# A change to a kernel

A Trainium2 kernel in raw Bass. Each change is traced through the code before it is run; then its result is given, and at the end why.

## The inputs

The reference program's inputs, by name, type and shape:

~~~text
x: float32 [4096, 128]
adj: float32 [4096, 4096]
L0_gnn_W_l: float32 [128, 128]
L0_gnn_W_r: float32 [128, 128]
L0_gnn_W_h: float32 [128, 128]
L0_gnn_W_g: float32 [128, 128]
L0_gnn_gamma: float32 [1]
L1_gnn_d_list: float32 [3, 4096]
L1_gnn_weight: float32 [128, 128]
L1_gnn_filt: float32 [3, 4096]
L1_gnn_bias: float32 [128]
~~~

## The kernel

This version passes the check below. Parts that the changes do not touch are left out, as marked.

~~~python
import concourse.bass as bass
from concourse import mybir
from contextlib import ExitStack
def preln_attention_graph_kernel(nc, x, adj, w_l, w_r, w_h, w_g, gamma, d_list, weight, filt, bias, out):
    f32, f32r = mybir.dt.float32, mybir.dt.float32r
    ALU, ACT, AX = mybir.AluOpType, mybir.ActivationFunctionType, mybir.AxisListType
    N, D = x.shape
    P = 128
    SQ = 32
    NQ = P // SQ
    TILES = N // P
    HALF = N // 2
    SEG = HALF // NQ
    HT = TILES // 2
    EPS = 1e-5
    ROWS = 512
    BLOCKS = ROWS // SQ
    CT = ROWS // P
    GC = HALF // ROWS
    UT = 2
    UNITS = HT // UT
    UE = UT * ROWS
    LU = 4
    LOADS = UNITS // LU
    NT, NH, NL = 4, 8, 4
    LOAD_INC = 16 * NQ
    POOL_E = 704
    RT = 4
    RG = HT // RT
    GROUPS = ((0, (0, 1), False),
              (1, (1, 0), True),
              (1, (1,), False),
              (0, (0, 1), True),
              (1, (1, 0), False),
              (0, (0,), False))
    FIRST_VISIT = [GC * sum(len(x[1]) for x in GROUPS[:g]) for g in range(len(GROUPS))]
    QR = 256
    QCH = N // QR
    QT = QR // P
    SG = 1024
    SUNITS = QT * (N // SG)
    PK = 2
    PUNITS = TILES // PK
    NPT = 4
    ctx = ExitStack()
    with ctx:
        def sb(name, shape, dt=f32):
            return ctx.enter_context(nc.sbuf_tensor(name, shape, dt))
        def sem(name):
            return ctx.enter_context(nc.semaphore(name))
        stat_hi = sb("stat_hi", [P, TILES, D], f32r)
        stat_lo = sb("stat_lo", [P, TILES, D], f32r)
# ... lines 53 to 55 left out
        raw = sb("raw", [P, 2 * QT * N])
# ... lines 57 to 62 left out
        xw_hi = keyT_hi.rearrange("p (t d) -> p t d", d=D)
        xw_lo = keyT_lo.rearrange("p (t d) -> p t d", d=D)
        adj_hi = [split[:, i * UE:(i + 1) * UE] for i in range(NH)]
        adj_lo = [split[:, (NH + i) * UE:(NH + i + 1) * UE] for i in range(NL)]
        LE = LU * UE
        adj_in = [raw[:, 0:LE], raw[:, 2 * LE:3 * LE]]
        turned = [raw[:, LE + i * UE:LE + (i + 1) * UE] for i in range(NT)]
        xwT = raw[:, 3 * LE:3 * LE + HALF]
        yT = raw[:, 3 * LE + HALF:3 * LE + 2 * HALF]
# ... lines 72 to 83 left out
        bias_sb = sb("bias_sb", [P, CT, D])
# ... lines 85 to 90 left out
        nmax = sb("nmax", [P, 2, QT])
        rsum = sb("rsum", [P, 2, QT])
        coef = sb("coef", [P, 2, QT])
        uT = sb("uT", [P, ROWS])
        bt_half, btT = uT[:, 0:QR], uT[:, QR:2 * QR]
        hn = sb("hn", [P, CT, D])
        zrow = hn
        h2T = sb("h2T", [P, ROWS])
        outb = sb("outb", [P, CT, D])
        bank = [ctx.enter_context(nc.psum_tensor(f"bank{i}", [P, 2 * 512], f32)) for i in range(4)]
        sco_ps = [bank[0], bank[1]]
        pT_ps = [bank[2][:, 0:512], bank[2][:, 512:1024], bank[3][:, 512:1024]]
        pv_ps = bank[3][:, 0:512]
        q_ps = bank[3][:, 512:512 + QR]
        one = [bank[i // 2][:, 512 * (i % 2):512 * (i % 2) + 512] for i in range(8)]
        acc_ps, dual_ps = bank[0], bank[1]
        row_ps, h2_ps, xw_ps = one[4], one[5], one[6]
        st_ps = [one[7], one[6]]
        x_in = sem("x_in"); resid_in = sem("resid_in"); w_in = sem("w_in")
        ident_set = sem("ident_set"); ident_ok = sem("ident_ok")
        dve_step = sem("dve_step")
        stats_ok = sem("stats_ok"); norm_ok = sem("norm_ok"); srow_ok = sem("srow_ok"); products_ok = sem("products_ok")
        key_hi_ok = sem("key_hi_ok")
        pe_setup = sem("pe_setup")
        var_ok = sem("var_ok"); std_ok = sem("std_ok")
        h_ok = sem("h_ok"); hT_ps = sem("hT_ps"); keyT_done = sem("keyT_done"); stat_done = sem("stat_done")
        q_raw = sem("q_raw"); q_split = sem("q_split"); qh_ok = sem("qh_ok")
        sco_raw = sem("sco_raw"); sco_out = sem("sco_out"); max_ok = sem("max_ok"); exp_ok = sem("exp_ok")
        pT_raw = sem("pT_raw"); pT_hi_ok = sem("pT_hi_ok"); pT_ok = sem("pT_ok"); pv_unit = sem("pv_unit")
        bt_half_ok = sem("bt_half_ok"); bt_ok = sem("bt_ok"); att_raw = sem("att_raw"); att_ok = sem("att_ok")
        adj_loaded = [sem(f"adj_loaded{i}") for i in range(LOADS)]
        adj_turned = sem("adj_turned"); hi_ok = sem("hi_ok"); lo_dve = sem("lo_dve"); lo_pool = sem("lo_pool")
        unit_done = sem("unit_done")
        acc_out = sem("acc_out"); dual_out = sem("dual_out"); rows_raw = sem("rows_raw"); rows_ok = sem("rows_ok")
        var2_ok = sem("var2_ok"); std2_ok = sem("std2_ok"); hn_ok = sem("hn_ok")
        h2_raw = sem("h2_raw"); h2T_ok = sem("h2T_ok"); xw_raw = sem("xw_raw"); xw_out = sem("xw_out")
        y_ok = sem("y_ok"); part_raw = sem("part_raw"); part_ok = sem("part_ok")
        st_raw = sem("st_raw"); z_ok = sem("z_ok"); st_hi = sem("st_hi"); st_lo = sem("st_lo")
        out_ready = sem("out_ready"); stored = sem("stored")
        from_one = {"scalar": (acc_out, dual_out, h2T_ok, xw_out), "vector": (rows_ok, y_ok, part_ok, out_ready),
                    "tensor": (rows_raw, h2_raw, part_raw, xw_raw), "sync": (stored,)}
        def start_counts(eng, name):
            for s in from_one[name]:
                eng.sem_inc(s, 1)
        def wait(eng, s, value):
            if isinstance(value, int) and value <= 0:
                return
            eng.wait_ge(s, value + 1 if any(s is x for xs_ in from_one.values() for x in xs_) else value)
        def passes(eng, chunk, flush):
            last = None
            for g in range(len(GROUPS)):
                chunk(g, 0, last)
                with eng.Fori(1, GC) as k:
                    chunk(g, k, (g, k - 1))
                last = (g, GC - 1)
            flush(last)
        def visit_number(g, k, j):
            return FIRST_VISIT[g] + len(GROUPS[g][1]) * k + j
        def ahead(before, plan, u):
            for pos, step in plan:
                if pos == u:
                    step()
        def at(c, size):
            return slice(c, c + size) if isinstance(c, int) else bass.ds(c, size)
        def stacked(t2d, b):
            return t2d[:, P * b:P * (b + 1)]
        def key_columns(kT, g):
            v = kT.rearrange("p (h q b s) -> p h b q s", h=2, q=NQ, s=SQ)
            return v[:, g // (HT // 4), 4 * (g % (HT // 4)):4 * (g % (HT // 4)) + 4]
        def stacked_rows(yh, q):
            return yh.rearrange("p (b q s) -> p q b s", q=NQ, s=SQ)[:, at(q, 1)].rearrange("p q b s -> p (q b) s")
        def tile_of(t3d, t):
            return t3d[:, t, :] if isinstance(t, int) else t3d[:, bass.ds(t, 1), :].rearrange("p a d -> p (a d)")
        W_LOADS = 5 + 1 + CT + 2 * 2 * NQ
        block = ctx.enter_context(nc.Block())
        @block.sync
        def _(sp):
            start_counts(sp, "sync")
            xq = x.rearrange("(h q b s) d -> h q s b d", h=2, q=NQ, s=SQ)
            for h in range(2):
                for q in range(NQ):
                    sp.dma_start(xs[SQ * q:SQ * (q + 1), HT * h:HT * (h + 1), :], xq[h, q]).then_inc(x_in, 16)
            for t, w in ((wl_sb, w_l), (wr_sb, w_r), (wh_sb, w_h), (wg_sb, w_g), (w1_sb[:, :], weight)):
                sp.dma_start(t, w[:, :]).then_inc(w_in, 16)
            sp.dma_start(gamma_sb[:, :], gamma[None, :].to_broadcast([P, 1])).then_inc(w_in, 16)
            for t in range(CT):
                sp.dma_start(bias_sb[:, t, :], bias[None, :].to_broadcast([P, D])).then_inc(w_in, 16)
            for t, w in ((dl, d_list), (fl, filt)):
                for h in range(2):
                    for q in range(NQ):
                        sp.dma_start(t[HT * h:HT * (h + 1), :, SQ * q:SQ * (q + 1)],
                                     w.rearrange("j (h q b s) -> h q b j s", h=2, q=NQ, s=SQ)[h, q]).then_inc(w_in, 16)
            sp.dma_start(resid[:, :, :], x.rearrange("(t p) d -> p t d", p=P)).then_inc(resid_in, 16)
            av = adj.rearrange("(c a r) (h q l w) -> q h c l r a w", a=BLOCKS, r=SQ, h=2, q=NQ, l=LOADS)
            ov = out.rearrange("(c t p) d -> c p t d", t=CT, p=P)
            def load(g, k, j, l, rows):
                cols = GROUPS[g][1]
                v = visit_number(g, k, j)
                if isinstance(v, int) and v == 0:
                    sp.wait_ge(pT_raw, PUNITS * (QCH - 1 + l))
                else:
                    wait(sp, adj_turned, UNITS * v + LU * l - (LOADS - 1) * LU)
                dst = adj_in[l].rearrange("p (a w) -> p a w", a=BLOCKS)
                for q in reversed(range(NQ)):
                    src = av[q, cols[j], at(rows, 1), l]
                    sp.dma_start(dst[SQ * q:SQ * (q + 1)], src.rearrange("c r a w -> (c r) a w"))\
                      .then_inc(adj_loaded[l], 16)
            def store(g, k):
                n = GC * (g - 4) + k
                wait(sp, out_ready, n + 1)
                sp.dma_start(ov[at(GC * GROUPS[g][0] + k, 1)].rearrange("c p t d -> (c p) t d"), outb[:, :, :])\
                  .then_inc(stored, 16)
            def chunk(g, k, after):
                rows = GC * GROUPS[g][0] + k
                if not isinstance(k, int):
                    rows = sp.snap(rows)
                for j in range(len(GROUPS[g][1])):
                    for l in range(LOADS):
                        load(g, k, j, l, rows)
                if after and after[0] >= 4:
                    store(*after)
            passes(sp, chunk, lambda after: store(*after))
            wait(sp, stored, 16 * 2 * GC)
        @block.gpsimd
        def _(pool):
            nc.gpsimd.memset(eps_sb[:, :], EPS).then_inc(ident_ok, 1)
            nc.gpsimd.memset(ident[:, :], 0.0).then_inc(ident_set, 1)
            pool.wait_ge(ident_set, 1)
            nc.gpsimd.affine_select(out=ident[:, :], in_=ident[:, :], compare_op=ALU.not_equal, fill=1.0,
                                    base=0, pattern=[[-1, P]], channel_multiplier=1).then_inc(ident_ok, 1)
            def chunk(g, k, after):
                for j in range(len(GROUPS[g][1])):
                    for u in range(UNITS):
                        n = UNITS * visit_number(g, k, j) + u
                        wait(pool, hi_ok, n + 1)
                        wait(pool, unit_done, n - NL + 1)
                        nc.gpsimd.tensor_tensor(adj_lo[u % NL][:, 0:POOL_E], turned[u % NT][:, 0:POOL_E],
                                                adj_hi[u % NH][:, 0:POOL_E].bitcast(f32), ALU.subtract)\
                          .then_inc(lo_pool, 1)
            passes(pool, chunk, lambda after: None)
        @block.vector
        def _(dve):
            start_counts(dve, "vector")
            count = [0]
            def link(ins):
                count[0] = count[0] + 1
                ins.then_inc(dve_step, 1)
                dve.wait_ge(dve_step, count[0])
            def mean_and_var(t0, t1):
                m = [mom[:, i, t0:t1] for i in range(6)]
                s = stats[:, t0:t1, :]
                link(nc.vector.tensor_tensor(m[0], s[:, :, 1], s[:, :, 4], ALU.add))
                link(nc.vector.tensor_tensor(m[1], s[:, :, 1], s[:, :, 4], ALU.subtract))
                link(nc.vector.tensor_tensor(m[3], s[:, :, 2], s[:, :, 5], ALU.add))
                link(nc.vector.tensor_scalar(m[2], m[0], 0.5, None, ALU.mult))
                link(nc.vector.scalar_tensor_tensor(m[4], m[1], 0.25, m[1], ALU.mult, ALU.mult))
                return nc.vector.scalar_tensor_tensor(m[5], m[3], 1.0 / D, m[4], ALU.mult, ALU.add)
            dve.wait_ge(x_in, 16 * 2 * NQ)
            with dve.Fori(0, TILES - 3, 4) as t0:
                for t in range(4):
                    nc.vector.bn_stats(tile_of(stats, t0 + t), tile_of(xs, t0 + t)).then_inc(stats_ok, 1)
            dve.wait_ge(stats_ok, TILES)
            mean_and_var(0, TILES).then_inc(var_ok, 1)
            dve.wait_ge(std_ok, 1)
            link(nc.vector.reciprocal(mom[:, 1, :], mom[:, 0, :]))
            with dve.Fori(0, TILES - 3, 4) as t0:
                for t in range(4):
                    nc.vector.tensor_scalar(tile_of(xs, t0 + t), tile_of(xs, t0 + t), mom[:, 2, at(t0 + t, 1)],
                                            mom[:, 1, at(t0 + t, 1)], ALU.subtract, ALU.mult).then_inc(norm_ok, 1)
            dve.wait_ge(norm_ok, TILES)
            G = TILES // 4
            for g in range(4):
                h = xs[:, G * g:G * (g + 1), :]
                nc.vector.tensor_scalar(h, h, 0.0, None, ALU.max).then_inc(h_ok, 1)
            for g in range(4):
                dve.wait_ge(stat_done, g + 1)
# ... lines 267 to 272 left out
            link(nc.vector.tensor_tensor(srow, fl[:, 0, :], fl[:, 1, :], ALU.add))
            nc.vector.tensor_tensor(srow, srow, fl[:, 2, :], ALU.add).then_inc(srow_ok, 1)
            dve.wait_ge(pe_setup, 1)
            nc.vector.tensor_copy(wT[:, :, :], one[0][:, 0:3 * D].rearrange("p (a d) -> p a d", a=3))\
# ... lines 277 to 282 left out
            for g in range(TILES // 4):
# ... lines 284 to 286 left out
                ps = one[2 + g % 2].rearrange("p (b q s) -> p b q s", b=4, q=NQ)
                nc.vector.tensor_tensor(lo, ps, hi.bitcast(f32), ALU.subtract).then_inc(keyT_done, 1)
            dve.wait_ge(resid_in, 16)
            def q_part(c):
                wait(dve, qh_ok, c + 1)
                nc.vector.tensor_tensor(q_lo, q_ps, q_hi.bitcast(f32), ALU.subtract).then_inc(q_split, 1)
            def score_part(c, h):
                wait(dve, pT_raw, PUNITS * (c - 1))
                for u in range(SUNITS):
                    wait(dve, sco_raw, SUNITS * c + u + 1)
# ... lines 297 to 306 left out
            def prob_part(c):
                for u in range(PUNITS):
                    n = PUNITS * c + u
                    wait(dve, pT_hi_ok, n + 1)
                    s = probT[:, u % NPT]
                    nc.vector.tensor_tensor(s[:, :, 1, :], pT_ps[u % 3].rearrange("p (k r) -> p k r", k=PK),
                                            s[:, :, 0, :].bitcast(f32), ALU.subtract).then_inc(pT_ok, 1)
                wait(dve, bt_half_ok, c + 1)
                nc.vector.tensor_tensor(btT, pv_ps[:, 0:QR], bt_half, ALU.add).then_inc(bt_ok, 1)
            def att_part(c, h, base):
                wait(dve, exp_ok, c + 1)
                count[0] = base
                link(nc.vector.reciprocal(coef[:, h, :], rsum[:, h, :]))
                link(nc.vector.tensor_scalar(coef[:, h, :], coef[:, h, :], gamma_sb[:, 0:1], None, ALU.mult))
                wait(dve, att_raw, c + 1)
                for t in range(QT):
                    r = tile_of(resid, QT * c + t)
                    last = nc.vector.scalar_tensor_tensor(r, pv_ps[:, D * t:D * (t + 1)], coef[:, h, t:t + 1], r,
                                                          ALU.mult, ALU.add)
                last.then_inc(att_ok, 1)
# ... lines 327 to 333 left out
            def step(c, h):
                score_part(c + 1, 1 - h)
                att_part(c - 1, 1 - h, base0 + 2 * (c - 1))
                q_part(c + 2)
                prob_part(c)
# ... lines 339 to 346 left out
            att_part(c + 1, 0, base0 + 2 * (c + 1))
            prob_part(c + 2)
            att_part(c + 2, 1, base0 + 2 * (c + 2))
            dve.wait_ge(att_ok, QCH)
            def turn(v, u):
                n = UNITS * v + u
                l = u // LU
                if u % LU == 0:
                    wait(dve, adj_loaded[l], LOAD_INC * (v + 1))
                wait(dve, hi_ok, n - NT + 1)
                wait(dve, lo_pool, n - NT + 1)
                src = adj_in[l].rearrange("p (a b s) -> p b a s", a=BLOCKS, s=SQ)[:, UT * (u % LU):UT * (u % LU) + UT]
                dst = turned[u % NT].rearrange("p (b a s) -> p b a s", b=UT, s=SQ)
                nc.vector.transpose(dst, src).then_inc(adj_turned, 1)
            def low(v, u):
                n = UNITS * v + u
                wait(dve, hi_ok, n + 1)
                wait(dve, unit_done, n - NL + 1)
                nc.vector.tensor_tensor(adj_lo[u % NL][:, POOL_E:], turned[u % NT][:, POOL_E:],
                                        adj_hi[u % NH][:, POOL_E:].bitcast(f32), ALU.subtract).then_inc(lo_dve, 1)
            LN_LINKS = 1 + 5 + 1
            base_rows = count[0]
            def rows_first(c):
                count[0] = base_rows + LN_LINKS * c
                wait(dve, rows_raw, c + 1)
                r = resid[:, at(CT * c, CT), :]
                wait(dve, h2_raw, c)
                nc.vector.tensor_tensor(hn[:, :, :], row_ps.rearrange("p (t d) -> p t d", t=CT), r, ALU.add)\
                  .then_inc(rows_ok, 1)
                wait(dve, rows_ok, c + 1)
                for t in range(CT):
                    nc.vector.bn_stats(stats[:, t, :], hn[:, t, :])
                link(nc.vector.tensor_tensor(r, hn[:, :, :], bias_sb[:, :, :], ALU.add))
                mean_and_var(0, CT).then_inc(var2_ok, 1)
            def rows_second(c):
                count[0] = base_rows + LN_LINKS * c + 6
                wait(dve, std2_ok, c + 1)
                link(nc.vector.reciprocal(mom[:, 1, 0:CT], mom[:, 0, 0:CT]))
                for t in range(CT):
                    last = nc.vector.tensor_scalar(hn[:, t, :], hn[:, t, :], mom[:, 2, t:t + 1], mom[:, 1, t:t + 1],
                                                   ALU.subtract, ALU.mult)
                last.then_inc(hn_ok, 1)
            def add_y(k):
                wait(dve, acc_out, 2 * GC + k + 1)
                y = stacked_rows(yT, k)
                nc.vector.tensor_tensor(y, uT[:, :].rearrange("p (b s) -> p b s", s=SQ), y, ALU.add).then_inc(y_ok, 1)
            def add_part(k):
                wait(dve, part_raw, k + 1)
                r = resid[:, at(CT * k, CT), :]
                nc.vector.tensor_tensor(r, h2_ps.rearrange("p (t d) -> p t d", t=CT), r, ALU.add).then_inc(part_ok, 1)
            def rows_out(g, k):
                n = GC * (g - 4) + k
                wait(dve, rows_raw, 2 * GC + n + 1)
                wait(dve, stored, 16 * n)
                nc.vector.tensor_tensor(outb[:, :, :], row_ps.rearrange("p (t d) -> p t d", t=CT),
                                        resid[:, at(CT * (GC * GROUPS[g][0] + k), CT), :], ALU.add).then_inc(out_ready, 1)
            def restack(g, i):
                m = RG * g + i
                ps = st_ps[i % 2].rearrange("p (t d) -> p t d", t=RT)
                t0 = HT * GROUPS[g][0] + RT * i
                if g < 2:
                    dve.wait_ge(st_hi, m + 1)
                    nc.vector.tensor_tensor(xw_lo[:, t0:t0 + RT, :], ps, xw_hi[:, t0:t0 + RT, :].bitcast(f32),
                                            ALU.subtract).then_inc(st_lo, 1)
                else:
                    dve.wait_ge(st_raw, m + 1)
                    dve.wait_ge(st_lo, m)
                    for t in range(RT):
                        last = nc.vector.tensor_scalar(zrow[:, t, :], ps[:, t, :], scale[:, t0 + t:t0 + t + 1], None,
                                                       ALU.mult)
                    last.then_inc(z_ok, 1)
                    dve.wait_ge(st_hi, m + 1)
                    nc.vector.tensor_tensor(stat_lo[:, t0:t0 + RT, :], zrow[:, :, :],
                                            stat_hi[:, t0:t0 + RT, :].bitcast(f32), ALU.subtract).then_inc(st_lo, 1)
            def plan_of(after, g):
                if not after:
                    return []
                a, k = after
                first, second = {1: (4, 5), 2: (3, 3)}.get(g, (6, 8)) if a < g else (6, 8)
                plan = []
                if a < 2:
                    c = GC * a + k
                    plan = [(first, lambda: rows_first(c)), (second, lambda: rows_second(c))]
                elif a == 2:
                    plan = [(4, lambda: add_y(k))]
                elif a == 3:
                    plan = [(7, lambda: add_part(k))]
                else:
                    plan = [(6, lambda: rows_out(a, k))]
                if a < g and a < 4:
                    start, by = {0: (8, 1), 1: (3, 0), 2: (5, 1), 3: (6, 1)}[a]
                    plan += [(start + by * i, lambda i=i: restack(a, i)) for i in range(RG)]
                return plan
            turn(0, 0)
            def chunk(g, k, after):
                plan = plan_of(after, g)
                for j in range(len(GROUPS[g][1])):
                    v = visit_number(g, k, j)
                    for u in range(UNITS):
                        ahead(after, plan, UNITS * j + u)
                        if u < UNITS - 1:
                            turn(v, u + 1)
                        elif not (g == len(GROUPS) - 1 and isinstance(k, int) and k == GC - 1):
                            turn(v + 1, 0)
                        low(v, u)
            def flush(after):
                rows_out(*after)
            last = None
            for g in range(len(GROUPS)):
                chunk(g, 0, last)
                end = GC if g < len(GROUPS) - 1 else GC - 1
                with dve.Fori(1, end) as k:
                    chunk(g, k, (g, k - 1))
                if end < GC:
                    chunk(g, GC - 1, (g, GC - 2))
                last = (g, GC - 1)
            flush(last)
        @block.scalar
        def _(act):
# ... lines 466 to 469 left out
            G = TILES // 4
            for g in range(4):
                act.wait_ge(h_ok, g + 1)
                nc.scalar.activation(stat_hi[:, G * g:G * (g + 1), :], xs[:, G * g:G * (g + 1), :],
                                     ACT.Copy).then_inc(stat_done, 1)
            for g in range(TILES // 4):
                act.wait_ge(hT_ps, g + 1)
                hi = key_columns(keyT_hi, g)
                ps = one[2 + g % 2].rearrange("p (b q s) -> p b q s", b=4, q=NQ)
                nc.scalar.activation(hi, ps, ACT.Copy).then_inc(key_hi_ok, 1)
            def q_part(c):
                wait(act, q_raw, c + 1)
                wait(act, sco_raw, SUNITS * c)
                nc.scalar.activation(q_hi, q_ps, ACT.Copy).then_inc(qh_ok, 1)
            def exp_part(c, h):
                wait(act, max_ok, c + 1)
                for t in range(QT):
                    last = nc.scalar.activation(scores[:, h, t, :], scores[:, h, t, :], ACT.Exp,
                                                bias=nmax[:, h, t:t + 1], scale=-1.0, accum_out=rsum[:, h, t:t + 1])
                last.then_inc(exp_ok, 1)
            def prob_part(c):
                for u in range(PUNITS):
                    n = PUNITS * c + u
                    wait(act, pT_raw, n + 1)
                    wait(act, pv_unit, n - NPT + 1)
                    nc.scalar.activation(probT[:, u % NPT][:, :, 0, :],
                                         pT_ps[u % 3].rearrange("p (k r) -> p k r", k=PK), ACT.Copy)\
                      .then_inc(pT_hi_ok, 1)
                wait(act, pv_unit, PUNITS * (c + 1))
                nc.scalar.activation(bt_half, pv_ps[:, QR:2 * QR], ACT.Copy).then_inc(bt_half_ok, 1)
            q_part(0)
            q_part(1)
            exp_part(0, 0)
            def step(c, h):
                q_part(c + 2)
                prob_part(c)
                exp_part(c + 1, 1 - h)
# ... lines 507 to 513 left out
            prob_part(QCH - 1)
            def take(g, k):
                o = GC * g + k
                wait(act, unit_done, UNITS * (visit_number(g, k, len(GROUPS[g][1]) - 1) + 1))
                src = acc_ps[:, at(512 * (k % 2), 512)]
                if g == 3:
                    wait(act, st_raw, RG * 3)
                    nc.scalar.activation(stacked_rows(yT, k), src.rearrange("p (b s) -> p b s", s=SQ), ACT.Copy)\
                      .then_inc(acc_out, 1)
                    return
                if g < 2:
                    wait(act, rows_raw, o)
                elif g == 2:
                    wait(act, rows_raw, 2 * GC)
                    wait(act, y_ok, k)
                else:
                    wait(act, y_ok, GC)
                    wait(act, rows_raw, 2 * GC + GC * (g - 4) + k)
                nc.scalar.activation(uT[:, :], src, ACT.Copy).then_inc(acc_out, 1)
            def take_dual(g, k):
                src = dual_ps[:, at(512 * (k % 2), 512)]
                if g == 1:
                    dst, src = stacked_rows(yT, k), src.rearrange("p (b s) -> p b s", s=SQ)
                else:
                    dst = h2T[:, :]
                    wait(act, xw_raw, 2 * GC)
                    wait(act, part_raw, k)
                wait(act, unit_done, UNITS * (visit_number(g, k, len(GROUPS[g][1]) - 1) + 1))
                nc.scalar.activation(dst, src, ACT.Copy).then_inc(dual_out, 1)
            def std2(c):
                wait(act, var2_ok, c + 1)
                nc.scalar.activation(mom[:, 0, 0:CT], mom[:, 5, 0:CT], ACT.Sqrt, bias=eps_sb[:, 0:1]).then_inc(std2_ok, 1)
            def relu_out(c):
                wait(act, h2_raw, c + 1)
                wait(act, xw_raw, c)
                nc.scalar.activation(h2T[:, :], h2_ps, ACT.Relu).then_inc(h2T_ok, 1)
            def take_xw(g, k):
                wait(act, xw_raw, GC * g + k + 1)
                if g == 1:
                    wait(act, st_raw, RG)
                nc.scalar.activation(stacked_rows(xwT, k), xw_ps.rearrange("p (b s) -> p b s", s=SQ), ACT.Copy)\
                  .then_inc(xw_out, 1)
            def restack(g, i):
                m = RG * g + i
                t0 = HT * GROUPS[g][0] + RT * i
                if g < 2:
                    act.wait_ge(st_raw, m + 1)
                    nc.scalar.activation(xw_hi[:, t0:t0 + RT, :], st_ps[i % 2].rearrange("p (t d) -> p t d", t=RT),
                                         ACT.Copy).then_inc(st_hi, 1)
                else:
                    act.wait_ge(z_ok, m - 2 * RG + 1)
                    nc.scalar.activation(stat_hi[:, t0:t0 + RT, :], zrow[:, :, :], ACT.Copy).then_inc(st_hi, 1)
            def plan_of(after, g):
                if not after:
                    return []
                a, k = after
                c = GC * a + k
                if a < 2:
                    at_take, at_std, at_relu, at_xw = ({1: (2, 4, 6, 7), 2: (3, 3, 3, 3)}.get(g) if a < g
                                                       else (3, 7, 11, 13))
                    plan = [(at_take, lambda: take(a, k))]
                    if a == 1:
                        plan += [(at_take, lambda: take_dual(a, k))]
                    plan += [(at_std, lambda: std2(c)), (at_relu, lambda: relu_out(c)), (at_xw, lambda: take_xw(a, k))]
                elif a == 2:
                    plan = [(3, lambda: take(a, k))]
                elif a == 3:
                    plan = [(3, lambda: take(a, k)), (3, lambda: take_dual(a, k))]
                else:
                    plan = [(3, lambda: take(a, k))]
                if a < g and a < 4:
                    start, by = {0: (8, 1), 1: (3, 0), 2: (6, 1), 3: (7, 1)}[a]
                    plan += [(start + by * i, lambda i=i: restack(a, i)) for i in range(RG)]
                return plan
            def chunk(g, k, after):
                plan = plan_of(after, g)
                for j in range(len(GROUPS[g][1])):
                    for u in range(UNITS):
                        ahead(after, plan, UNITS * j + u)
                        n = UNITS * visit_number(g, k, j) + u
                        wait(act, adj_turned, n + 1)
                        wait(act, unit_done, n - NH + 1)
                        nc.scalar.activation(adj_hi[u % NH], turned[u % NT], ACT.Copy).then_inc(hi_ok, 1)
            passes(act, chunk, lambda after: take(*after))
        @block.tensor
        def _(pe):
            start_counts(pe, "tensor")
            mm, tr = nc.tensor.matmul, nc.tensor.transpose
            pe.wait_ge(ident_ok, 2)
            pe.wait_ge(w_in, 16 * W_LOADS)
            for i, w in enumerate((wl_sb, wr_sb, wh_sb)):
                last = tr(one[0][:, D * i:D * (i + 1)], w, ident[:, :])
            last.then_inc(pe_setup, 1)
            for g in range(TILES // 4):
                pe.wait_ge(h_ok, g // 2 + 1)
                wait(pe, keyT_done, g - 1)
                for b in range(4):
                    last = tr(one[2 + g % 2][:, P * b:P * (b + 1)], xs[:, 4 * g + b, :], ident[:, :])
# ... lines 612 to 618 left out
            def queries(c):
                wait(pe, q_split, c)
                wait(pe, pT_ok, PUNITS * (c - 2))
                k_hi, k_lo = keyT_hi[:, at(QR * c, QR)], keyT_lo[:, at(QR * c, QR)]
                mm(q_ps, g_hi[:, :], k_hi, start=True, stop=False)
                mm(q_ps, g_hi[:, :], k_lo, start=False, stop=False)
                mm(q_ps, g_lo[:, :], k_hi, start=False, stop=True).then_inc(q_raw, 1)
            def score_part(c):
                wait(pe, q_split, c + 1)
                for u in range(SUNITS):
                    wait(pe, sco_out, SUNITS * c + u - 1)
                    t, g = u // (N // SG), u % (N // SG)
                    for a, k, s, e in ((q_hi, keyT_hi, True, False), (q_hi, keyT_lo, False, False),
                                       (q_lo, keyT_hi, False, True)):
                        for j in range(2):
                            col = SG * g + 512 * j
                            last = mm(sco_ps[u % 2][:, 512 * j:512 * (j + 1)], a[:, P * t:P * (t + 1)],
                                      k[:, col:col + 512], start=s, stop=e)
                    last.then_inc(sco_raw, 1)
            def prob_turn(c, h, u):
                n = PUNITS * c + u
                wait(pe, pT_ok, n - 2 if u >= 3 else PUNITS * c)
                if u == 2:
                    wait(pe, q_split, c + 3 if not isinstance(c, int) or c + 3 <= QCH else QCH)
                for k in range(PK):
                    for t in range(QT):
                        last = tr(pT_ps[u % 3][:, QR * k + P * t:QR * k + P * (t + 1)],
                                  stacked(scores[:, h, t, :], PK * u + k), ident[:, :])
                last.then_inc(pT_raw, 1)
            def prob_use(c, u):
                wait(pe, pT_ok, PUNITS * c + u + 1)
                for k in range(PK):
                    b = PK * u + k
# ... lines 652 to 660 left out
            def prob_part(c, h):
                wait(pe, exp_ok, c + 1)
                prob_turn(c, h, 0)
                prob_turn(c, h, 1)
                prob_turn(c, h, 2)
                wait(pe, att_ok, c)
                for u in range(PUNITS):
                    prob_use(c, u)
                    if u + 3 < PUNITS:
                        prob_turn(c, h, u + 3)
            def att_rows(c):
                wait(pe, bt_ok, c + 1)
                for t in range(QT):
                    last = mm(pv_ps[:, D * t:D * (t + 1)], btT[:, P * t:P * (t + 1)], whg[:, :], start=True, stop=True)
                last.then_inc(att_raw, 1)
            pe.wait_ge(products_ok, 2)
            pe.wait_ge(keyT_done, TILES // 4)
            queries(0)
            score_part(0)
# ... lines 680 to 683 left out
            def step(c, h):
                score_part(c + 1)
                att_rows(c - 1)
                queries(c + 2)
                prob_part(c, h)
            with pe.Fori(1, QCH - 4, 2) as c:
                step(c, 1)
                step(c + 1, 0)
            c = QCH - 3
            step(c, 1)
            score_part(c + 2)
            att_rows(c)
            prob_part(c + 1, 0)
            att_rows(c + 1)
            prob_part(c + 2, 1)
            att_rows(c + 2)
            stats_of = ((stat_hi, stat_lo), (stat_hi, stat_lo), (xw_hi, xw_lo), (xw_hi, xw_lo),
                        (stat_hi, stat_lo), (stat_hi, stat_lo))
            dual_stats_of = {1: (xw_hi, xw_lo), 3: (stat_hi, stat_lo)}
            def unit(g, k, j, u, acc, dual):
                n = UNITS * visit_number(g, k, j) + u
                cols = GROUPS[g][1]
                wait(pe, lo_pool, n + 1)
                wait(pe, lo_dve, n + 1)
                if isinstance(k, int) and k == 0 and g in (1, 3, 4) and j == 1:
                    wait(pe, st_lo, RG * {1: 0, 3: 2, 4: 3}[g] + UT * u // RT + 1)
                for b in range(UT):
                    t = HT * cols[j] + UT * u + b
                    hi, lo = adj_hi[u % NH][:, ROWS * b:ROWS * (b + 1)], adj_lo[u % NL][:, ROWS * b:ROWS * (b + 1)]
                    begin, end = u == 0 and b == 0, u == UNITS - 1 and b == UT - 1
                    if dual is not None:
                        s_hi, s_lo = dual_stats_of[g]
                        mm(dual, s_hi[:, t, :], hi, start=begin, stop=False)
                        mm(dual, s_hi[:, t, :], lo, start=False, stop=False)
                        mm(dual, s_lo[:, t, :], hi, start=False, stop=end)
                    s_hi, s_lo = stats_of[g]
                    mm(acc, s_hi[:, t, :], hi, start=begin and j == 0, stop=False)
                    mm(acc, s_hi[:, t, :], lo, start=False, stop=False)
                    last = mm(acc, s_lo[:, t, :], hi, start=False, stop=end and j == len(cols) - 1)
                last.then_inc(unit_done, 1)
            def sum_rows(g, k):
                wait(pe, acc_out, GC * g + k + 1)
                if g < 2:
                    wait(pe, rows_ok, GC * g + k)
                else:
                    wait(pe, out_ready, GC * (g - 4) + k)
                for t in range(CT):
                    last = tr(row_ps[:, P * t:P * (t + 1)], uT[:, P * t:P * (t + 1)], ident[:, :])
                last.then_inc(rows_raw, 1)
            def part_rows(k):
                wait(pe, dual_out, GC + k + 1)
                wait(pe, part_ok, k)
                for t in range(CT):
                    last = tr(h2_ps[:, P * t:P * (t + 1)], h2T[:, P * t:P * (t + 1)], ident[:, :])
                last.then_inc(part_raw, 1)
            def norm_cols(c):
                wait(pe, hn_ok, c + 1)
                wait(pe, h2T_ok, c)
                for t in range(CT):
                    last = tr(h2_ps[:, P * t:P * (t + 1)], hn[:, t, :], ident[:, :])
                last.then_inc(h2_raw, 1)
            def times_weight(c):
                wait(pe, h2T_ok, c + 1)
                wait(pe, xw_out, c)
                mm(xw_ps, w1_sb[:, :], h2T[:, :], start=True, stop=True).then_inc(xw_raw, 1)
            def restack(g, i):
                m = RG * g + i
                if i == 0:
                    if g < 2:
                        wait(pe, xw_out, GC * (g + 1))
                    elif g == 2:
                        wait(pe, y_ok, GC)
                    else:
                        wait(pe, acc_out, 4 * GC)
                wait(pe, st_lo, m - 1)
                for t in range(RT):
                    last = tr(st_ps[i % 2][:, P * t:P * (t + 1)], stacked(xwT if g < 2 else yT, RT * i + t), ident[:, :])
                last.then_inc(st_raw, 1)
            def plan_of(after, g):
                if not after:
                    return []
                a, k = after
                c = GC * a + k
                plan = []
                if a < 2:
                    at_rows, at_norm, at_weight = {1: (2, 5, 6), 2: (0, 0, 0)}.get(g) if a < g else (3, 8, 11)
                    plan = [(at_rows, lambda: sum_rows(a, k)), (at_norm, lambda: norm_cols(c)),
                            (at_weight, lambda: times_weight(c))]
                elif a == 3:
                    plan = [(5, lambda: part_rows(k))]
                elif a > 3:
                    plan = [(4, lambda: sum_rows(a, k))]
                if a < g and a < 4:
                    start, by = {0: (7, 1), 1: (0, 0), 2: (4, 1), 3: (5, 1)}[a]
                    plan += [(start + by * i, lambda i=i: restack(a, i)) for i in range(RG)]
                    if a == 1:
                        plan += [(0, lambda: pe.wait_ge(st_lo, 2 * RG))]
                return plan
            def chunk(g, k, after):
                plan = plan_of(after, g)
                acc = acc_ps[:, at(512 * (k % 2), 512)]
                wait(pe, acc_out, GC * g + k - 1)
                for j in range(len(GROUPS[g][1])):
                    dual = None
                    if GROUPS[g][2] and j == 1:
                        dual = dual_ps[:, at(512 * (k % 2), 512)]
                        wait(pe, dual_out, GC * (g // 2) + k - 1)
                    for u in range(UNITS):
                        ahead(after, plan, UNITS * j + u)
                        unit(g, k, j, u, acc, dual)
            passes(pe, chunk, lambda after: sum_rows(*after))
_INS = ['x', 'adj', 'L0_gnn_W_l', 'L0_gnn_W_r', 'L0_gnn_W_h', 'L0_gnn_W_g', 'L0_gnn_gamma', 'L1_gnn_d_list',
        'L1_gnn_weight', 'L1_gnn_filt', 'L1_gnn_bias']
_OUTS = [((4096, 128), 'float32')]
def kernel(**inputs):
# ... lines 799 to 804 left out
    for name in _INS:
        a = _np.ascontiguousarray(inputs[name])
        arrays[f"in_{name}_dram"] = a
        args.append(nc.dram_tensor(f"in_{name}_dram", a.shape, _mybir.dt.from_np(a.dtype), kind="ExternalInput").ap())
    for i, (shape, dtype) in enumerate(_OUTS):
        dt = _mybir.dt.from_np(_np.dtype(dtype))
        args.append(nc.dram_tensor(f"out_{i}_dram", shape, dt, kind="ExternalOutput").ap())
# ... lines 812 to 815 left out
~~~

## The check

Each version is built for the chip and then run in the instruction-level simulator with its race detector on. The run must end, and the outputs must be finite and agree with the reference within bounds. A version can fail by a data race, a semaphore race, a deadlock, NaN or inf, wrong values, a read of memory that it has not written, or a refusal by the build. The simulator fills memory that was never written with NaN and refuses most reads of bytes that still belong to an earlier tile.

## Change 1, to the kernel above

~~~diff
--- before.py
+++ after.py
@@ -25,6 +25,8 @@
     NT, NH, NL = 4, 8, 4
     LOAD_INC = 16 * NQ
     POOL_E = 704
+    POOL_E_SINGLE = 832
+    WHOLE = (1, 5)
     RT = 4
     RG = HT // RT
     GROUPS = ((0, (0, 1), False),
@@ -33,6 +35,7 @@
               (0, (0, 1), True),
               (1, (1, 0), False),
               (0, (0,), False))
+    DUAL = [[x[2] and j == len(x[1]) - 1 for j in range(len(x[1]))] for x in GROUPS]
     FIRST_VISIT = [GC * sum(len(x[1]) for x in GROUPS[:g]) for g in range(len(GROUPS))]
     QR = 256
     QCH = N // QR
@@ -97,6 +100,11 @@
         zrow = hn
         h2T = sb("h2T", [P, ROWS])
         outb = sb("outb", [P, CT, D])
+        WT = UT * len(WHOLE)
+        xwT_tiles, yT_tiles = (t[:, 0:WT * D].rearrange("p (t d) -> p t d", d=D) for t in (xwT, yT))
+        h_whole = [yT_tiles, outb]
+        xw_whole = [xwT_tiles, outb]
+        z_whole = [xwT_tiles, bias_sb]
         bank = [ctx.enter_context(nc.psum_tensor(f"bank{i}", [P, 2 * 512], f32)) for i in range(4)]
         sco_ps = [bank[0], bank[1]]
         pT_ps = [bank[2][:, 0:512], bank[2][:, 512:1024], bank[3][:, 512:1024]]
@@ -125,6 +133,7 @@
         var2_ok = sem("var2_ok"); std2_ok = sem("std2_ok"); hn_ok = sem("hn_ok")
         h2_raw = sem("h2_raw"); h2T_ok = sem("h2T_ok"); xw_raw = sem("xw_raw"); xw_out = sem("xw_out")
         y_ok = sem("y_ok"); part_raw = sem("part_raw"); part_ok = sem("part_ok")
+        whole_ok = sem("whole_ok")
         st_raw = sem("st_raw"); z_ok = sem("z_ok"); st_hi = sem("st_hi"); st_lo = sem("st_lo")
         out_ready = sem("out_ready"); stored = sem("stored")
         from_one = {"scalar": (acc_out, dual_out, h2T_ok, xw_out), "vector": (rows_ok, y_ok, part_ok, out_ready),
@@ -146,6 +155,10 @@
             flush(last)
         def visit_number(g, k, j):
             return FIRST_VISIT[g] + len(GROUPS[g][1]) * k + j
+        def is_whole(g, j, u):
+            return u in WHOLE and not DUAL[g][j]
+        def split_count(g, j, u):
+            return 2 if u and is_whole(g, j, u - 1) else 1
         def ahead(before, plan, u):
             for pos, step in plan:
                 if pos == u:
@@ -182,7 +195,6 @@
                                      w.rearrange("j (h q b s) -> h q b j s", h=2, q=NQ, s=SQ)[h, q]).then_inc(w_in, 16)
             sp.dma_start(resid[:, :, :], x.rearrange("(t p) d -> p t d", p=P)).then_inc(resid_in, 16)
             av = adj.rearrange("(c a r) (h q l w) -> q h c l r a w", a=BLOCKS, r=SQ, h=2, q=NQ, l=LOADS)
-            ov = out.rearrange("(c t p) d -> c p t d", t=CT, p=P)
             def load(g, k, j, l, rows):
                 cols = GROUPS[g][1]
                 v = visit_number(g, k, j)
@@ -195,11 +207,6 @@
                     src = av[q, cols[j], at(rows, 1), l]
                     sp.dma_start(dst[SQ * q:SQ * (q + 1)], src.rearrange("c r a w -> (c r) a w"))\
                       .then_inc(adj_loaded[l], 16)
-            def store(g, k):
-                n = GC * (g - 4) + k
-                wait(sp, out_ready, n + 1)
-                sp.dma_start(ov[at(GC * GROUPS[g][0] + k, 1)].rearrange("c p t d -> (c p) t d"), outb[:, :, :])\
-                  .then_inc(stored, 16)
             def chunk(g, k, after):
                 rows = GC * GROUPS[g][0] + k
                 if not isinstance(k, int):
@@ -207,9 +214,7 @@
                 for j in range(len(GROUPS[g][1])):
                     for l in range(LOADS):
                         load(g, k, j, l, rows)
-                if after and after[0] >= 4:
-                    store(*after)
-            passes(sp, chunk, lambda after: store(*after))
+            passes(sp, chunk, lambda after: None)
             wait(sp, stored, 16 * 2 * GC)
         @block.gpsimd
         def _(pool):
@@ -218,15 +223,30 @@
             pool.wait_ge(ident_set, 1)
             nc.gpsimd.affine_select(out=ident[:, :], in_=ident[:, :], compare_op=ALU.not_equal, fill=1.0,
                                     base=0, pattern=[[-1, P]], channel_multiplier=1).then_inc(ident_ok, 1)
+            def add_whole(dst, hi, lo, half):
+                for w, u in enumerate(WHOLE):
+                    t = HT * half + UT * u
+                    nc.gpsimd.tensor_tensor(dst[half][:, UT * w:UT * (w + 1), :], hi[:, t:t + UT, :].bitcast(f32),
+                                            lo[:, t:t + UT, :].bitcast(f32), ALU.add).then_inc(whole_ok, 1)
+            pool.wait_ge(keyT_done, 1)
+            add_whole(h_whole, stat_hi, stat_lo, 1)
+            pool.wait_ge(pT_raw, PUNITS * QCH)
+            add_whole(h_whole, stat_hi, stat_lo, 0)
             def chunk(g, k, after):
                 for j in range(len(GROUPS[g][1])):
+                    e = POOL_E if DUAL[g][j] else POOL_E_SINGLE
                     for u in range(UNITS):
+                        if g == 2 and isinstance(k, int) and u == UNITS - 1:
+                            pool.wait_ge(st_lo, 2 * RG)
+                            add_whole(xw_whole, xw_hi, xw_lo, 0)
+                        if is_whole(g, j, u):
+                            continue
                         n = UNITS * visit_number(g, k, j) + u
                         wait(pool, hi_ok, n + 1)
                         wait(pool, unit_done, n - NL + 1)
-                        nc.gpsimd.tensor_tensor(adj_lo[u % NL][:, 0:POOL_E], turned[u % NT][:, 0:POOL_E],
-                                                adj_hi[u % NH][:, 0:POOL_E].bitcast(f32), ALU.subtract)\
-                          .then_inc(lo_pool, 1)
+                        nc.gpsimd.tensor_tensor(adj_lo[u % NL][:, 0:e], turned[u % NT][:, 0:e],
+                                                adj_hi[u % NH][:, 0:e].bitcast(f32), ALU.subtract)\
+                          .then_inc(lo_pool, split_count(g, j, u))
             passes(pool, chunk, lambda after: None)
         @block.vector
         def _(dve):
@@ -353,17 +373,23 @@
                 l = u // LU
                 if u % LU == 0:
                     wait(dve, adj_loaded[l], LOAD_INC * (v + 1))
-                wait(dve, hi_ok, n - NT + 1)
-                wait(dve, lo_pool, n - NT + 1)
+                if u in WHOLE:
+                    wait(dve, unit_done, n - NT + 1)
+                else:
+                    wait(dve, hi_ok, n - NT + 1)
+                    wait(dve, lo_pool, n - NT + 1)
+                    wait(dve, lo_dve, n - NT + 1)
                 src = adj_in[l].rearrange("p (a b s) -> p b a s", a=BLOCKS, s=SQ)[:, UT * (u % LU):UT * (u % LU) + UT]
                 dst = turned[u % NT].rearrange("p (b a s) -> p b a s", b=UT, s=SQ)
                 nc.vector.transpose(dst, src).then_inc(adj_turned, 1)
-            def low(v, u):
+            def low(g, j, v, u):
                 n = UNITS * v + u
+                e = POOL_E if DUAL[g][j] else POOL_E_SINGLE
                 wait(dve, hi_ok, n + 1)
                 wait(dve, unit_done, n - NL + 1)
-                nc.vector.tensor_tensor(adj_lo[u % NL][:, POOL_E:], turned[u % NT][:, POOL_E:],
-                                        adj_hi[u % NH][:, POOL_E:].bitcast(f32), ALU.subtract).then_inc(lo_dve, 1)
+                nc.vector.tensor_tensor(adj_lo[u % NL][:, e:], turned[u % NT][:, e:],
+                                        adj_hi[u % NH][:, e:].bitcast(f32), ALU.subtract)\
+                  .then_inc(lo_dve, split_count(g, j, u))
             LN_LINKS = 1 + 5 + 1
             base_rows = count[0]
             def rows_first(c):
@@ -448,7 +474,8 @@
                             turn(v, u + 1)
                         elif not (g == len(GROUPS) - 1 and isinstance(k, int) and k == GC - 1):
                             turn(v + 1, 0)
-                        low(v, u)
+                        if not is_whole(g, j, u):
+                            low(g, j, v, u)
             def flush(after):
                 rows_out(*after)
             last = None
@@ -540,6 +567,11 @@
                     wait(act, part_raw, k)
                 wait(act, unit_done, UNITS * (visit_number(g, k, len(GROUPS[g][1]) - 1) + 1))
                 nc.scalar.activation(dst, src, ACT.Copy).then_inc(dual_out, 1)
+            ov = out.rearrange("(c t p) d -> c p t d", t=CT, p=P)
+            def store(g, k):
+                wait(act, out_ready, GC * (g - 4) + k + 1)
+                nc.scalar.dma_start(ov[at(GC * GROUPS[g][0] + k, 1)].rearrange("c p t d -> (c p) t d"),
+                                    outb[:, :, :]).then_inc(stored, 16)
             def std2(c):
                 wait(act, var2_ok, c + 1)
                 nc.scalar.activation(mom[:, 0, 0:CT], mom[:, 5, 0:CT], ACT.Sqrt, bias=eps_sb[:, 0:1]).then_inc(std2_ok, 1)
@@ -555,13 +587,22 @@
                   .then_inc(xw_out, 1)
             def restack(g, i):
                 m = RG * g + i
-                t0 = HT * GROUPS[g][0] + RT * i
+                half = GROUPS[g][0]
+                t0 = HT * half + RT * i
+                rows = st_ps[i % 2].rearrange("p (t d) -> p t d", t=RT) if g < 2 else zrow
                 if g < 2:
                     act.wait_ge(st_raw, m + 1)
+                else:
+                    act.wait_ge(z_ok, m - 2 * RG + 1)
+                for w, u in enumerate(WHOLE):
+                    if UT * u // RT == i and g > 0:
+                        t = UT * u - RT * i
+                        nc.scalar.activation((xw_whole if g < 2 else z_whole)[half][:, UT * w:UT * (w + 1), :],
+                                             rows[:, t:t + UT, :], ACT.Copy)
+                if g < 2:
                     nc.scalar.activation(xw_hi[:, t0:t0 + RT, :], st_ps[i % 2].rearrange("p (t d) -> p t d", t=RT),
                                          ACT.Copy).then_inc(st_hi, 1)
                 else:
-                    act.wait_ge(z_ok, m - 2 * RG + 1)
                     nc.scalar.activation(stat_hi[:, t0:t0 + RT, :], zrow[:, :, :], ACT.Copy).then_inc(st_hi, 1)
             def plan_of(after, g):
                 if not after:
@@ -580,7 +621,7 @@
                 elif a == 3:
                     plan = [(3, lambda: take(a, k)), (3, lambda: take_dual(a, k))]
                 else:
-                    plan = [(3, lambda: take(a, k))]
+                    plan = [(3, lambda: take(a, k)), (7, lambda: store(a, k))]
                 if a < g and a < 4:
                     start, by = {0: (8, 1), 1: (3, 0), 2: (6, 1), 3: (7, 1)}[a]
                     plan += [(start + by * i, lambda i=i: restack(a, i)) for i in range(RG)]
@@ -590,11 +631,17 @@
                 for j in range(len(GROUPS[g][1])):
                     for u in range(UNITS):
                         ahead(after, plan, UNITS * j + u)
+                        if is_whole(g, j, u):
+                            continue
                         n = UNITS * visit_number(g, k, j) + u
                         wait(act, adj_turned, n + 1)
                         wait(act, unit_done, n - NH + 1)
-                        nc.scalar.activation(adj_hi[u % NH], turned[u % NT], ACT.Copy).then_inc(hi_ok, 1)
-            passes(act, chunk, lambda after: take(*after))
+                        nc.scalar.activation(adj_hi[u % NH], turned[u % NT], ACT.Copy)\
+                          .then_inc(hi_ok, split_count(g, j, u))
+            def flush(after):
+                take(*after)
+                store(*after)
+            passes(act, chunk, flush)
         @block.tensor
         def _(pe):
             start_counts(pe, "tensor")
@@ -699,16 +746,29 @@
             att_rows(c + 2)
             stats_of = ((stat_hi, stat_lo), (stat_hi, stat_lo), (xw_hi, xw_lo), (xw_hi, xw_lo),
                         (stat_hi, stat_lo), (stat_hi, stat_lo))
+            whole_of = (h_whole, h_whole, xw_whole, xw_whole, z_whole, z_whole)
+            whole_made = {(0, 0): 2, (0, 1): 0, (3, 0): 4}
             dual_stats_of = {1: (xw_hi, xw_lo), 3: (stat_hi, stat_lo)}
             def unit(g, k, j, u, acc, dual):
                 n = UNITS * visit_number(g, k, j) + u
                 cols = GROUPS[g][1]
-                wait(pe, lo_pool, n + 1)
-                wait(pe, lo_dve, n + 1)
+                whole = is_whole(g, j, u)
+                if whole:
+                    wait(pe, adj_turned, n + 1)
+                    if isinstance(k, int) and (g, j) in whole_made:
+                        wait(pe, whole_ok, whole_made[g, j] + WHOLE.index(u) + 1)
+                else:
+                    wait(pe, lo_pool, n + 1)
+                    wait(pe, lo_dve, n + 1)
                 if isinstance(k, int) and k == 0 and g in (1, 3, 4) and j == 1:
                     wait(pe, st_lo, RG * {1: 0, 3: 2, 4: 3}[g] + UT * u // RT + 1)
                 for b in range(UT):
                     t = HT * cols[j] + UT * u + b
+                    if whole:
+                        w = UT * WHOLE.index(u) + b
+                        last = mm(acc, whole_of[g][cols[j]][:, w, :], turned[u % NT][:, ROWS * b:ROWS * (b + 1)],
+                                  start=False, stop=False)
+                        continue
                     hi, lo = adj_hi[u % NH][:, ROWS * b:ROWS * (b + 1)], adj_lo[u % NL][:, ROWS * b:ROWS * (b + 1)]
                     begin, end = u == 0 and b == 0, u == UNITS - 1 and b == UT - 1
                     if dual is not None:
~~~

### Trace

1. Hunks, with TILES=32, HT=16, GC=4, UNITS=8, UE=1024, RG=4, WT=4, PUNITS·QCH=256.
- Constants: `POOL_E_SINGLE`=832, `WHOLE`=(1,5). `DUAL` is true only for (1,1) and (3,1).
- Views: `h_whole`=[yT 0:512, outb], `xw_whole`=[xwT 0:512, outb], `z_whole`=[xwT 0:512, bias_sb], each [128,4,128] f32.
- New semaphore `whole_ok`; helpers `is_whole`, `split_count`.
- Sync: `store` removed with its `out_ready` wait.
- Pool: `add_whole` three times; whole units skipped; `lo_pool` +2 after a skip.
- DVE: `turn` waits change; `low` uses `e`; `lo_dve` +2.
- ACT: `store` at position 7 and in flush; `restack` copies; `hi_ok` +2.
- PE: whole units run one f32 matmul per tile straight from `turned`.

2. Counts. In a non-dual visit with base B, `hi_ok`, `lo_pool` and `lo_dve` reach B+1 (u0), B+3 (u2), B+4, B+5, B+7 (u6), B+8. Dual visits step by 1 to B+8. Does a wait name a skipped value, B+2 or B+6? The `n + 1` waits run only for split units. In `turn`, `n - NT + 1` gives previous base +5, +7, +8 for u=0,2,3 and B+1, B+3, B+4 for u=4,6,7. Each is hit exactly by the unit that last used the slot. The Trainium skill, "Trainium Kernel Development and Optimization", lists compute increments as 1; the printed lines show no check that refuses 2, so a refusal stays a small open risk.

3. Slot `turned[1]`, shared by u=1 and u=5. PE reads it after `wait(pe, adj_turned, n + 1)`. The overwrite waits `unit_done >= n - 3`, the unit four back. If that unit was split, its `unit_done` follows `lo_pool` and `lo_dve`, which follow `hi_ok`. All readers are covered. Pool writes `0:e` and DVE `e:` with the same `e` per (g,j); reuse of `adj_lo` across a change of `e` sits behind `unit_done >= n - NL + 1`. The new `lo_dve` self-wait names a `low` issued earlier on DVE.

4. Can the `unit_done` wait in `turn` close a cycle? DVE at positions 0, 4, 8, 12 now needs the PE unit three positions back.
- Groups 0 and 1, inner chunks: position 12 needs unit 9, behind `norm_cols` at 8, which needs `rows_second` at DVE 8.
- Chunk (1,0): unit 9 needs `st_lo >= 1`, given at DVE 8.
- Chunk (2,0): PE waits `st_lo >= 8` at position 0, given at DVE 3. Before that `turn(v,1)` needs only B−2; the first in-group need is DVE 4.
- Chunk (3,0): DVE 8 needs unit 5, behind PE restacks wanting `y_ok >= 4` (DVE 4) and `st_lo >= 8`.
Every need is met by an earlier DVE position.

5. `h_whole[1]`=outb. Pool reads tiles 18,19,26,27 after `keyT_done >= 1`. DVE has by then passed `stat_done` 1..4, covering `stat_hi`. The writes of `stat_lo` are not printed; lines 267 to 272 follow the `stat_done` waits and precede the `keyT_done` instruction on DVE. `whole_ok` becomes 1,2; PE (0,1) waits 0+1 and 0+2. Visit (1,0) reads it later on PE.

6. `h_whole[0]` is raw columns 14336:14848. The earlier users of `raw` are defined in omitted lines. Pool writes after `pT_raw >= 256`, the last attention transpose, the same value the `adj_in[1]` load waits for at v=0. `whole_ok` becomes 3,4; PE (0,0) waits 3,4. The next writer, `take_dual(1,0)`, waits `unit_done` past all of group 0. Visit (1,1), the other column-0 visit, is dual and never reads it.

7. `xw_whole[1]`=outb, written in ACT `restack(1,i)`. For u=1, 2//4=0, so i=0, t=2; for u=5, 10//4=2, so i=2, t=2. These are tiles 18,19,26,27, matching PE's `t`. The write follows `st_raw >= m+1`, raised by PE transposes issued after group 1's matmuls; the Trainium skill, "PSUM — Partial Sum Buffer", says matmuls complete in program order. The copies carry no increment, but `st_hi` comes from the next ACT instruction, and that page calls the ScalarE queue strict FIFO. DVE reads `st_ps` after `st_hi`, so no bank is shared at once. PE reads outb after `st_lo >= 8`. `rows_out` rewrites outb only from group 4 on, behind `rows_raw`.

8. `xw_whole[0]`=xwT. Pool writes once (g=2, k=0, u=7) after `st_lo >= 8`, which follows the PE transposes of `xwT`, `take_xw(1,3)` and all writes of `xw_hi`/`xw_lo`. `whole_ok` becomes 5,6; PE (3,0) waits 5,6.

9. `z_whole[1]`=bias_sb, written in `restack(2,·)` after `z_ok`. The last bias read is `rows_first(7)` in DVE chunk (2,0), with a `link` wait. PE reads it in (4,0), having waited `st_lo` up to 12 in (3,1). `z_whole[0]` is written in `restack(3,·)` after `z_ok`, which follows `st_raw`, which follows group 3's reads of xwT. PE (4,1) waits `st_lo >= 13` for u=1 and 15 for u=5, that is i=0 and i=2. `zrow` is rewritten only after `st_lo >= m`, behind `st_hi`.

10. The store on ACT. At position 7 it waits `out_ready` n+1, from DVE position 6, which needs PE `sum_rows` at 4 and ACT `take` at 3, all earlier. Group 5 chunks have positions 0..7, so 7 fires. Stores: (4,0..3), (5,0..2), flush (5,3), eight in all, and sync waits 128+1. The start count of `stored` still comes from sync. The first `rows_out` has a symbolic k and waits `stored >= 1`; no store can issue before its `out_ready`, so only that count can meet it. Later waits 17, 33, …, 113 see one DMA in flight. ACT is a legal DMA issuer.

11. The matmul. Both operands are f32 SBUF, stationary [128,128], moving [128,512], output one bank. `begin` is at u=0 and `end` at u=7, neither whole, so `start=False` adds onto bits set by unit 0. Values: (hi+lo)·adj replaces the three-term product, at equal or better precision. Pool operands are SBUF only, on the same partitions. No SBUF is added.

12. Weighing. No certain fault was found: no skipped count is awaited, no cycle forms, and each alias has a writer before its first read. Residual risks are a refusal over the +2 increments, the f32 matmul inside an f32r group or the loop-indexed DMA on ACT, and the omitted `stat_lo` and `raw` lines. The riskiest new access is Pool's write into `xwT`, closed by `pool.wait_ge(st_lo, 2 * RG)` before it and by the `whole_ok` wait before PE reads it. The version should pass.

Verdict before the run: it passes the check (chance of passing: 80 in 100).

### Result

The version passed the check.

## Why change 1 passed

A near version failed with a data race:

~~~text
RaceCondition: Single-core race (core 0)
WRITE(raw) without proper synchronization with prior op READ(raw) which is DVE instruction #600, but this WRITE is only synchronized with DVE instructions through #599.
Prior Instruction I-2162 : DVE TensorTensor wait:S[hi_ok]>=4 out=[dt.float32r@split_set+12096:[[12288, 128], [1, 192]]] in=[dt.float32@raw_set+8000:[[16384, 128], [1, 192]], dt.float32@split_set+3904:[[12288, 128], [1, 192]]] op=AluOpType.subtract  update:S[lo_dve]++1
[cut]
~~~

From that version to this one:

~~~diff
--- before.py
+++ after.py
@@ -379,4 +379,5 @@
                     wait(dve, hi_ok, n - NT + 1)
                     wait(dve, lo_pool, n - NT + 1)
+                    wait(dve, lo_dve, n - NT + 1)
                 src = adj_in[l].rearrange("p (a b s) -> p b a s", a=BLOCKS, s=SQ)[:, UT * (u % LU):UT * (u % LU) + UT]
                 dst = turned[u % NT].rearrange("p (b a s) -> p b a s", b=UT, s=SQ)
~~~

The tightest place is the reuse of the `turned` slots. `turn` rewrites `turned[u % NT]`, whose previous split unit was read by ACT, Pool and DVE's own `low`.

The near version's message shows that pair. The prior read, I-2162, is a DVE subtract waiting `hi_ok>=4`, so n=3. It reads `raw` at 8000 = 4096 + 3·1024 + 832 for 192 elements, which is `turned[3][:, 832:]`. The write is likely `turn(0, 7)`, which reuses slot 3 and waited only for `hi_ok` and `lo_pool` at 4.

The rule comes from the message: the write must be synchronized with read #600, but is covered only through #599. DVE queue order did not count. `wait(dve, lo_dve, n - NT + 1)` asks for 4, the value I-2162 raises.

In the old kernel DVE issues `low(n-2)` before `turn(n)`, and its wait `unit_done >= n-5` covers `low` only through unit n−6, not n−4. What the detector accepted there, likely a chain through `hi_ok` and `adj_turned`, is not shown by any run. In both kernels `low(0,3)` directly follows `turn(0,4)`. With unit 5 whole, `low(0,5)` and its wait for `hi_ok` 6, which would follow `turn(0,5)`, no longer stand before `turn(0,7)`, and `hi_ok` 4 and 5 do not reach `low(0,3)`.

The Trainium skill, "VectorE: DVE Perf Modes", measures same-engine read-after-write only; it does not say whether this write-after-read harms a chip (not run).

The trace in hindsight. Steps 2 and 3 decided it: for u=7 the waits name B+4, the unit that last used the slot. Step 3 noted that the `lo_dve` self-wait names an earlier `low`, and it checked only that the wait can be met; it never said the line closes a write-after-read race. Step 5 (`stat_lo` writes) and step 6 (earlier users of `raw`) rested on left-out lines. The pass settles, for the build and simulator only, the doubts over the +2 increments, the f32 matmul in an f32r group and the loop-indexed DMA on ACT.

To carry over. When a change lets some units skip an engine's step in a slot ring, list every reader of each slot again, the overwriting engine's own reads included, and find a semaphore wait that reaches each one before the rewrite.
